# A change to a kernel

A Trainium2 kernel in raw Bass. Each change is traced through the code before it is run; then its result is given, and at the end why.

## The inputs

From the reference program:

~~~python
kernel_name = 'mk_dlrm_tower_d1_rec_r8_e8f7d6'
~~~

The reference program's inputs, by name, type and shape:

~~~text
dense_ctx: float32 [2048, 16]
ids: int32 [2048, 26]
tbl_0: float32 [1250, 32]
tbl_1: float32 [125000, 32]
tbl_2: float32 [1000, 32]
tbl_3: float32 [1250, 32]
tbl_4: float32 [1250, 32]
tbl_5: float32 [12500, 32]
tbl_6: float32 [12500, 32]
tbl_7: float32 [1250, 32]
tbl_8: float32 [125000, 32]
tbl_9: float32 [1250, 32]
tbl_10: float32 [1000, 32]
tbl_11: float32 [1250, 32]
tbl_12: float32 [12500, 32]
tbl_13: float32 [125000, 32]
tbl_14: float32 [1250, 32]
tbl_15: float32 [12500, 32]
tbl_16: float32 [1250, 32]
tbl_17: float32 [1250, 32]
tbl_18: float32 [125000, 32]
tbl_19: float32 [125000, 32]
tbl_20: float32 [1250, 32]
tbl_21: float32 [12500, 32]
tbl_22: float32 [12500, 32]
tbl_23: float32 [1250, 32]
tbl_24: float32 [1250, 32]
tbl_25: float32 [1250, 32]
W_top1: float32 [272, 512]
b_top1: float32 [512]
W_top2: float32 [512, 256]
b_top2: float32 [256]
W_top3: float32 [256, 1]
L0_rec_W1: float32 [128, 26, 26]
L0_rec_b1: float32 [128]
L0_rec_W2: float32 [128, 128, 26]
L0_rec_b2: float32 [128]
~~~

## The kernel

This version passes the check below. Parts that the changes do not touch are left out, as marked.

~~~python
from contextlib import ExitStack
import concourse.bass as bass
from concourse import mybir
P = 128
BATCH, FIELDS, DIM = 2048, 26, 32
TILES = BATCH // P
QUADS = P // DIM
DENSE, HID1, HID2 = 16, 512, 256
M1, M2 = HID1 // P, HID2 // P
HOT = [20, 23, 24, 25, 2, 10]
ORDER = [f for f in range(FIELDS) if f not in HOT] + HOT
HOTS = len(HOT)
COLD = FIELDS - HOTS
HOT_P, HOT_CHUNKS = 125, 10
HOT_CHUNKS_OF = [10, 10, 10, 10, 8, 8]
ROUNDS = [range(0, 3), range(3, 6)]
PARTS = 3
FIRST_HOT = 1
STACK = [(0, 0, 0), (DENSE, 1, 0), (2 * DENSE, 2, 0), (64, 0, 1), (64 + DENSE, 1, 1), (96, 0, 2)]
STACK_ROWS = 96 + DENSE
HALF = FIELDS // 2
K0, L0, U0, V0 = 0, 4, 8, 9
GROUP_OF = [(K0, L0), (L0, U0), (U0, V0), (V0, HALF)]
BLOCK = 32
WITHIN = sum((b - a) * (b - a + 1) // 2 for a, b in GROUP_OF)
KL, KLU = (L0 - K0) * (U0 - L0), U0 - K0
# ... lines 27 to 52 stand in the diff
GR = 8
# ... lines 54 to 70 stand in the diff
        if q < b:
            return row + (q - a) * (q - a + 1) // 2, a
# ... lines 73 to 84 stand in the diff
def build(nc, ap, tables, out):
    f32, bf16, f16, i32 = mybir.dt.float32, mybir.dt.bfloat16, mybir.dt.float16, mybir.dt.int32
    ALU, ACT = mybir.AluOpType, mybir.ActivationFunctionType
    ctx = ExitStack()
    with ctx:
        def sb(name, shape, dt=f32):
            return ctx.enter_context(nc.sbuf_tensor(name, shape, dt))
        def pb(name, shape):
            return ctx.enter_context(nc.psum_tensor(name, shape, f32))
        def sem(name):
            return ctx.enter_context(nc.semaphore(name))
        idx_all = sb("idx_all", [P, TILES, FIELDS], i32)
        gathered = sb("gathered", [P, RING, FIELDS * DIM])
        et = [sb(f"et{p}", [P, DIM, COLS]) for p in range(2)]
        bd = [sb(f"bd{p}", [P, DIM, QUADS, COLS]) for p in range(2)]
# ... lines 100 to 106 stand in the diff
        h2 = sb("h2", [P, M2, P])
        y = sb("y", [1, YS, P])
        dense_t = sb("dense_t", [STACK_ROWS, BATCH], bf16)
        wt1 = sb("wt1", [P, 2, HID1])
        wt1d = sb("wt1d", [STACK_ROWS, HID1], bf16)
        wt2 = sb("wt2", [P, M1, HID2])
        small = sb("small", [P, M1 + 2 * M2 + 1])
        bt1, bt2 = small[:, 0:M1], small[:, M1:M1 + M2]
        wt3, b2c = small[:, M1 + M2:M1 + 2 * M2], small[:, M1 + 2 * M2:]
        b2k = sb("b2k", [P, 1])
        ident = sb("ident", [P, P])
        hot_table = sb("hot_table", [HOT_P, HOTS, HOT_CHUNKS, PARTS, DIM], bf16)
        one_hot = sb("one_hot", [P, HOT_CHUNKS, HOTS, P], bf16)
        row_i = sb("row_i", [HOT_P, HOT_CHUNKS], i32)
        row_no = sb("row_no", [HOT_P, HOT_CHUNKS])
# ... lines 122 to 133 stand in the diff
        tt0_mem = tt[0][:, :, :].rearrange("p s b -> p (s b)")
        wpack_t = tt0_mem[:, 0:WPACK_ALL]
        HOT_F = HOTS * HOT_CHUNKS * DIM
        hot_n = tt0_mem[0:HOT_P, WPACK_ALL:WPACK_ALL + HOT_F].rearrange("p (j c d) -> p j c d", j=HOTS, d=DIM)
        at = WPACK_ALL + HOT_F
        dense_flat = tt0_mem[:, at:at + TILES * DENSE]
        dense_n = dense_flat.rearrange("p (t f) -> p t f", f=DENSE)
        at += TILES * DENSE
        dense_part = [tt0_mem[:, at:at + TILES * DENSE].bitcast(bf16)[:, i * TILES * DENSE:(i + 1) * TILES * DENSE]
                      .rearrange("p (t f) -> p t f", f=DENSE) for i in range(2)]
        at += TILES * DENSE
        wz1_t = tt0_mem[:, at:at + 3 * P].rearrange("p (i h) -> p i h", h=P)
        assert at + 3 * P <= NSLOT * P
        wd = h1[:, :, :].rearrange("p m s -> p (m s)")[0:STACK_ROWS, :]
        dense_s = prod[1][:, :, :].rearrange("p r c -> p (r c)")[:, 0:TILES * STACK_ROWS].rearrange(
            "p (t f) -> p t f", f=STACK_ROWS)
# ... lines 150 to 157 stand in the diff
                return fold_kl[:, :, x0:x1, c0:c1]
            return fold_uv[:, :, x0 - U0:x1 - U0, c0:c1]
        ids_d = nc.dram_tensor("hot_ids_16", (TILES, HOTS * P), f16, kind="Internal").ap()
        ps_t = [pb(f"ps_t{n}", [P, 1024]) for n in range(2)]
        ps_z = pb("ps_z", [P, 512])
        ps_1 = pb("ps_1", [P, 512])
        ps_2 = pb("ps_2", [P, 512])
        ps_s = pb("ps_s", [P, 512])
        z1_ps, z2_ps = ps_z[:, 0:P], ps_z[:, P:2 * P]
        y_ps = ps_2[0:1, M2 * P:(M2 + 1) * P]
        last1_ps = [ps_t[m // 2][:, (m % 2) * 512:(m % 2) * 512 + P] for m in range(M1)]
        last2_ps = [ps_1[:, 0:P], ps_2[:, 0:P]]
# ... lines 170 to 173 left out
        cw_bank = [ps_z, ps_1, ps_2]
        s_idx, s_pack, s_w2, s_dense = sem("s_idx"), sem("s_pack"), [sem("s_w2a"), sem("s_w2b")], sem("s_dense")
        s_wz, s_hot, s_ids, s_wd, s_top = sem("s_wz"), sem("s_hot"), sem("s_ids"), sem("s_wd"), sem("s_top")
        s_ident0, s_ident, s_rows = sem("s_ident0"), sem("s_ident"), sem("s_rows")
        s_parts = sem("s_parts")
        s_ids_d = sem("s_ids_d")
        s_packed = sem("s_packed")
        s_wz_added = sem("s_wz_added")
        s_ones = sem("s_ones")
        s_prodc = sem("s_prodc")
        s_zero = sem("s_zero")
        s_own0 = sem("s_own0")
        s_dn_ps, s_dn_ev = sem("s_dn_ps"), sem("s_dn_ev")
        s_base_ps, s_base_ev = sem("s_base_ps"), sem("s_base_ev")
        s_fold = sem("s_fold")
        s_cw_ps, s_cw_ev = sem("s_cw_ps"), sem("s_cw_ev")
        s_hot_parts = sem("s_hot_parts")
        s_wparts = sem("s_wparts")
        s_b2 = sem("s_b2")
        ids_ready = [sem(f"ids_ready{p}") for p in range(2)]
        gather_done = [[sem(f"gather_done{b}{n}") for n in range(2)] for b in range(RING)]
        et_done = sem("et_done")
        one_hot_ready = [sem(f"one_hot_ready{i}") for i in range(2)]
        rows_picked = [sem(f"rows_picked{i}") for i in range(2)]
        rows_placed = [sem(f"rows_placed{i}") for i in range(2)]
        bd_ready = sem("bd_ready")
        prod_ready = [sem(f"prod_ready{h}") for h in range(2)]
        t_done = [sem(f"t_done{n}") for n in range(2)]
        t_copied = [sem(f"t_copied{n}") for n in range(2)]
        gx_ready = [sem(f"gx_ready{p}") for p in range(2)]
        z_done = sem("z_done")
        z_ready = sem("z_ready")
        top1_done, h1_ready = sem("top1_done"), sem("h1_ready")
        top2_done, h2_ready = sem("top2_done"), sem("h2_ready")
        y_done, y_ready = sem("y_done"), sem("y_ready")
        last1_done, last1_ready = sem("last1_done"), sem("last1_ready")
        last2_done, last2_ready = sem("last2_done"), sem("last2_ready")
# ... lines 211 to 223 stand in the diff
        def gathers_of(t, n):
            whole = HALF if n == 0 else HALF
            cold = HALF if n == 0 else HALF - HOTS
            return sum(whole if u < FIRST_HOT else cold for u in range(t % RING, t + 1, RING))
        block = ctx.enter_context(nc.Block())
        @block.sync
        def _(sp):
            sp.dma_start(idx_all[:, :, :], ap["idx"]).then_inc(s_idx, 16)
            sp.dma_start(wpack_all, ap["wa"]).then_inc(s_pack, 16)
            sp.dma_start(wpack_t, ap["wb"]).then_inc(s_pack, 16)
            for i in range(2):
                ds = slice(i * HALF, (i + 1) * HALF)
# ... lines 236 to 246 left out
                    wait(sp, one_hot_ready[i], hot_count(t - 2))
                sp.dma_start(ids_b[t % 2][:, :, 0:P], ids_d[t:t + 1, :].rearrange("a (j s) -> a j s", s=P)
                             .partition_broadcast(HOT_P).rearrange("p a j s -> p (a j) s")
                             ).then_inc(ids_ready[t % 2], 16)
            def move_gx(t):
                p, k = t % 2, t // 2
                sp.wait_ge(t_copied[0], GROUPS * (t + 1))
                wait(sp, z_done, t - 1)
                places = [gx[p], tt[p][:, SLOT_ONE[1], :], tt[p][:, SLOT_ONE[0], :]]
                for i, place in enumerate(places):
                    row, end = GX_FIRST[i], GX_FIRST[i] + GX[i]
                    while row < end:
# ... lines 259 to 265 stand in the diff
                sp.dma_start(out[t * P:(t + 1) * P, :].rearrange("b a -> a b"), y[:, t % YS, :]).then_inc(s_out[t % YS], 16)
            sp.wait_ge(s_hot_parts, 1)
            sp.dma_start(ids_d, ids_h[:, :]).then_inc(s_ids_d, 16)
            sp.wait_ge(s_ids_d, 16)
            spread_ids(1)
            spread_ids(2)
            for t in range(TILES):
                if t + 3 < TILES:
                    spread_ids(t + 3)
                move_gx(t)
                if t >= 3:
                    store_y(t - 3)
# ... lines 278 to 282 left out
        def _(pool):
            nc.gpsimd.memset(ident[:, :], 0.0).then_inc(s_ident0, 1)
            pool.wait_ge(s_ident0, 1)
            nc.gpsimd.affine_select(out=ident[:, :], in_=ident[:, :], compare_op=ALU.not_equal, fill=1.0, base=0,
# ... lines 287 to 291 left out
                b = t % RING
                if t == 2:
                    pool.wait_ge(s_base_ps, FIELDS)
                wait(pool, et_done, 2 * (t - RING + 1))
                for f in range(FIELDS if t < FIRST_HOT else COLD):
                    pool.indirect_dma_start(
                        out=gathered[:, b, f * DIM:(f + 1) * DIM], out_offset=None, in_=tables[f],
                        in_offset=bass.IndirectOffsetOnAxis(ap=idx_all[:, t, f:f + 1], axis=0),
                    ).then_inc(gather_done[b][f // HALF], 16)
        @block.vector
        def _(dve):
            nc.vector.memset(dense_s, 0.0).then_inc(s_parts, 1)
# ... lines 304 to 313 stand in the diff
            for row, part, _ in STACK:
                if part == 0:
                    nc.vector.tensor_copy(dense_s[:, :, row:row + DENSE], dense_part[0])
            nc.vector.tensor_tensor(dense_n, dense_n, dense_part[0], ALU.subtract).then_inc(s_parts, 1)
            dve.wait_ge(s_parts, 3)
            nc.vector.tensor_copy(dense_part[1], dense_n).then_inc(s_parts, 1)
            dve.wait_ge(s_parts, 4)
            for row, part, _ in STACK:
                if part == 1:
                    nc.vector.tensor_copy(dense_s[:, :, row:row + DENSE], dense_part[1])
            nc.vector.tensor_tensor(dense_s[:, :, 2 * DENSE:3 * DENSE], dense_n, dense_part[1], ALU.subtract
                                    ).then_inc(s_parts, 1)
# ... lines 326 to 329 left out
            dve.wait_ge(s_rows, 1)
            nc.vector.tensor_copy(row_no[:, :], row_i[:, :]).then_inc(s_hot_parts, 1)
            dve.wait_ge(s_hot, 16)
            for i in range(PARTS):
                nc.vector.tensor_copy(hot_table[:, :, :, i, :], hot_n).then_inc(s_hot_parts, 1)
                dve.wait_ge(s_hot_parts, 2 * i + 3)
                if i < PARTS - 1:
                    nc.vector.tensor_tensor(hot_n, hot_n, hot_table[:, :, :, i, :], ALU.subtract).then_inc(s_hot_parts, 1)
                    dve.wait_ge(s_hot_parts, 2 * i + 4)
            HOT_PARTS_DONE = 2 + 2 * PARTS - 1
            dve.wait_ge(s_wz, 32)
            nc.vector.tensor_tensor(wz1[:, :, :], wz1[:, :, :], wz1_t, ALU.add).then_inc(s_wz_added, 1)
# ... lines 342 to 348 stand in the diff
                for q in range(HALF):
                    row, p0 = within_row(q)
                    count = q - p0 + 1 - second
                    if count:
                        o = cb_all[:, :, :, row:row + count]
                        if second:
                            term = fold_half[:, :, q, p0:q, :].rearrange("p n y d -> p n d y")
                        else:
                            term = fold_half[:, :, p0:q + 1, q, :].rearrange("p n x d -> p n d x")
# ... lines 358 to 364 stand in the diff
                        else:
                            term = fold_half[:, n, p0:p1, q0:q1, :].rearrange("p x y d -> p d y x")
                        last = nc.vector.tensor_tensor(o, o, term, ALU.add)
                last.then_inc(s_fold, 1)
            def fold_kept(second):
                for q in range(HALF):
                    row, p0 = within_row(q)
                    g, count = group(q), q - p0 + 1 - second
                    if not count:
                        continue
                    size = GROUP_OF[g][1] - p0
                    fo = fold_own(p0, p0 + size, 0, TERMS_W[g]).rearrange("p n x (y d) -> p n x y d", y=size)
                    if second:
                        term = fo[:, :, q - p0, 0:q - p0, :].rearrange("p n y d -> p n d y")
# ... lines 379 to 401 stand in the diff
                if i == 0:
                    dve.wait_ge(ids_ready[t % 2], 16 * len(range(2 - t % 2, t + 1, 2)))
                wait(dve, rows_picked[i], hot_count(t - 1))
                fields = ROUNDS[i]
                js = slice(fields[0], fields[-1] + 1)
                for c in range(HOT_CHUNKS):
                    last = nc.vector.tensor_scalar(one_hot[0:HOT_P, c, js, :], ids_b[t % 2][:, js, 0:P],
                                                   row_no[:, c:c + 1], None, ALU.is_equal)
                last.then_inc(one_hot_ready[i], 1)
            def place_rows(t, i):
                dve.wait_ge(rows_picked[i], hot_count(t))
                fields = ROUNDS[i]
# ... lines 414 to 429 left out
            def products(t, h, n):
                e = et[t % 2][:, h * HR:(h + 1) * HR, :]
                dve.wait_ge(et_done, 2 * t + n + 1)
                if n == 0:
                    wait(dve, t_done[1], GROUPS * (t - 1) + GPH * (h + 1))
                    nc.vector.tensor_copy(prod[h][:, :, E_AT:E_AT + HALF], e[:, :, 0:HALF])
                f0 = AT_HALF[n]
                def within(q):
                    row, p0 = within_row(q)
                    at, count = BASE[n] + row, q - p0 + 1
                    return nc.vector.tensor_tensor(
                        prod[h][:, :, at:at + count], e[:, :, f0 + p0:f0 + q + 1],
                        e[:, :, f0 + q:f0 + q + 1].broadcast_to([P, HR, count]), ALU.mult)
                def across(row, q0, q1, p0, p1):
                    at, ny, nx = BASE[n] + X_AT + row, q1 - q0, p1 - p0
                    nc.vector.tensor_tensor(
                        prod[h][:, :, at:at + ny * nx].rearrange("p r (y x) -> p r y x", x=nx),
                        e[:, :, f0 + p0:f0 + p1].unsqueeze(2).broadcast_to([P, HR, ny, nx]),
                        e[:, :, f0 + q0:f0 + q1].unsqueeze(3).broadcast_to([P, HR, ny, nx]), ALU.mult)
# ... lines 449 to 464 left out
            dve.wait_ge(s_own0, 1)
# ... lines 466 to 469 left out
            dve.wait_ge(s_fold, 1)
            fold(1)
            dve.wait_ge(s_fold, 2)
            fold_kept(0)
            dve.wait_ge(s_fold, 3)
# ... lines 475 to 478 left out
            for i, (rows, left) in enumerate(((lower, lower), (lower, last_part))):
                nc.vector.tensor_copy(wt1d[rows, :], wd[rows]).then_inc(s_wparts, 1)
                dve.wait_ge(s_wparts, 2 * i + 1)
                nc.vector.tensor_tensor(wd[left], wd[left], wt1d[left, :], ALU.subtract).then_inc(s_wparts, 1)
                dve.wait_ge(s_wparts, 2 * i + 2)
            nc.vector.tensor_copy(wt1d[last_part, :], wd[last_part]).then_inc(s_wparts, 1)
            dve.wait_ge(s_cw_ps, len(CW_TURNS))
# ... lines 486 to 507 left out
        def _(act):
            act.dma_start(dense_n, ap["dense"]).then_inc(s_dense, 16)
            def copy(dst, src):
                return nc.scalar.activation(dst, src, ACT.Copy)
            def zero(p):
                return nc.scalar.activation(bd[p][:, :, :, :].rearrange("p r q s -> p r (q s)"),
                                            ident[:, 0:QUADS * COLS].unsqueeze(1).broadcast_to([P, DIM, QUADS * COLS]),
                                            ACT.Copy, scale=0.0)
            act.wait_ge(s_ident, 1)
            zero(0).then_inc(s_zero, 1)
            for i, ts in enumerate(DENSE_TURNS):
                act.wait_ge(s_dn_ps, i + 1)
                copy(dense_t[:, ts[0] * P:(ts[-1] + 1) * P],
                     dense_bank[i][0:STACK_ROWS, 0:len(ts) * P]).then_inc(s_dn_ev, 1)
            act.wait_ge(s_own0, 1)
            for x in range(FIELDS):
                n, q = x // HALF, x % HALF
# ... lines 525 to 541 stand in the diff
            act.wait_ge(s_top, 16 * 3)
            nc.scalar.mul(b2k[:, :], b2c, float(DIM)).then_inc(s_b2, 1)
            def diagonal(t, q):
                p = t % 2
                rows = slice(q * DIM, (q + 1) * DIM)
                if q == 0:
                    wait(act, t_done[1], GROUPS * (t - 1))
                    act.wait_ge(et_done, 2 * t + 2)
                    act.wait_ge(s_zero, min(t + 1, 2))
                last = copy(bd[p][rows, :, q, :], et[p][rows, :, :])
                if q == QUADS - 1:
                    last.then_inc(bd_ready, 1)
            def triples_out(t, g, n):
                p = t % 2
                if g == 0 and n == 0:
# ... lines 557 to 568 stand in the diff
                        ps_t[n][row:row + rows, :].rearrange("p (r w) -> p r w", w=RW)[:, :, 0:QUADS * COLS].rearrange(
                            "p r (q s) -> p s q r", q=QUADS)[:, c0:c0 + count, :, :])
                last.then_inc(t_copied[n], 1)
            def z_out(t):
                act.wait_ge(z_done, t + 1)
                wait(act, top1_done, t)
                copy(z[:, 0, :], z1_ps)
                if t == 0:
                    act.wait_ge(s_b2, 1)
                nc.scalar.activation(z[:, 1, :], z2_ps, ACT.Identity, bias=b2k[:, 0:1]).then_inc(z_ready, 1)
            def h1_out(t):
                act.wait_ge(top1_done, t + 1)
# ... lines 581 to 588 left out
                act.wait_ge(top2_done, t + 1)
                wait(act, y_done, t)
                for m in range(M2):
                    last = nc.scalar.activation(h2[:, m, :], ps_2[:, m * P:(m + 1) * P], ACT.Relu,
                                                bias=bt2[:, m:m + 1])
                last.then_inc(h2_ready, 1)
            def y_out(t):
                act.wait_ge(y_done, t + 1)
                wait(act, s_out[t % YS], 16 * (t // YS))
                copy(y[:, t % YS, :], last_y_ps if t == LAST else y_ps).then_inc(y_ready, 1)
            for q in range(QUADS):
                diagonal(0, q)
            for g in range(GROUPS):
                for n in range(2):
                    triples_out(0, g, n)
# ... lines 604 to 619 stand in the diff
            for s in range(1, TILES):
                if s >= 2:
                    z_out(s - 2)
                triples_out(s, 0, 0)
                triples_out(s, 0, 1)
                if s >= 2:
                    h1_out(s - 2)
                triples_out(s, 1, 0)
                if s < LAST:
                    diagonal(s + 1, 0)
                triples_out(s, 1, 1)
                if s < LAST:
# ... lines 632 to 635 left out
                if s < LAST:
# ... lines 637 to 640 left out
                if s < LAST:
# ... lines 642 to 644 left out
            z_out(LAST - 1)
            h1_out(LAST - 1)
            h2_out(LAST - 1)
            y_out(LAST - 1)
            z_out(LAST)
# ... lines 650 to 657 left out
            y_out(LAST)
        @block.tensor
        def _(pe):
            pe.wait_ge(s_ident, 1)
            pe.wait_ge(s_parts, 5)
            for i, ts in enumerate(DENSE_TURNS):
                for j, t in enumerate(ts):
                    last = nc.tensor.transpose(dense_bank[i][0:STACK_ROWS, j * P:(j + 1) * P], dense_s[:, t, :],
                                               ident[:, :])
                last.then_inc(s_dn_ps, 1)
            pe.wait_ge(s_packed, 1)
            for x in range(FIELDS):
                n, g = x // HALF, group(x % HALF)
                if x % HALF == 0:
                    pe.wait_ge(s_w2[n], 16)
# ... lines 673 to 679 stand in the diff
            pe.wait_ge(s_base_ev, FIELDS)
            def triples(t, g, n):
                p, h = t % 2, g // GPH
                if g % GPH == 0 and n == 0:
                    if h == 0:
                        pe.wait_ge(bd_ready, t + 1)
                    pe.wait_ge(prod_ready[h], t + 1)
                wait(pe, t_copied[n], GROUPS * t + g)
                for j in range(GR):
                    r = g * GR + j
                    last = nc.tensor.matmul(
                        ps_t[n][0:ROWS[n], j * RW:j * RW + QUADS * COLS],
                        prod[h][:, r - h * HR, BASE[n]:BASE[n] + ROWS[n]],
                        bd[p][:, r, :, :].rearrange("p q s -> p (q s)"), start=True, stop=True)
                last.then_inc(t_done[n], 1)
            def pick_rows(t, i):
                pe.wait_ge(one_hot_ready[i], hot_count(t))
                wait(pe, rows_placed[1 - i], hot_count(t) - (1 - i))
                for jj, j in enumerate(ROUNDS[i]):
                    chunks = HOT_CHUNKS_OF[j]
                    for c in range(chunks):
                        last = nc.tensor.matmul(ps_s[:, jj * PARTS * DIM:(jj + 1) * PARTS * DIM],
                                                one_hot[0:HOT_P, c, j, :],
                                                hot_table[:, j, c, :, :].rearrange("p i d -> p (i d)"),
                                                start=(c == 0), stop=(c == chunks - 1))
                last.then_inc(rows_picked[i], 1)
            def z2_part(t, lo, hi):
                p = t % 2
                if lo == 0:
                    for n in range(2):
# ... lines 710 to 717 stand in the diff
                if t == 0:
                    pe.wait_ge(s_wz_added, 1)
                pe.wait_ge(gx_ready[p], MOVED * (t // 2 + 1))
                nc.tensor.matmul(z1_ps, wz1[:, 2, :], gx[p][:, :], start=True, stop=False)
                for n in range(2):
                    last = nc.tensor.matmul(z1_ps, wz1[0:Z1_ROWS[n], n, :], tt[p][0:Z1_ROWS[n], SLOT_ONE[n], :],
                                            start=False, stop=(n == 1))
                last.then_inc(z_done, 1)
            def top1(t):
                if t == 0:
                    pe.wait_ge(s_wparts, 5)
# ... lines 729 to 743 left out
                    for c in range(M1):
                        last = nc.tensor.matmul(ps_2[:, m * P:(m + 1) * P], wt2[:, c, m * P:(m + 1) * P], h1[:, c, :],
                                                start=(c == 0), stop=(c == M1 - 1))
                last.then_inc(top2_done, 1)
            def top3(t):
                pe.wait_ge(h2_ready, t + 1)
                for c in range(M2):
                    last = nc.tensor.matmul(y_ps, wt3[:, c:c + 1], h2[:, c, :], start=(c == 0), stop=(c == M2 - 1))
                last.then_inc(y_done, 1)
            pe.wait_ge(s_prodc, 1)
            for g in range(GROUPS):
# ... lines 755 to 766 stand in the diff
                pick_rows(1, i)
            for i in range(2):
                pick_rows(2, i)
            pe.wait_ge(s_cw_ev, len(CW_TURNS))
            for s in range(1, TILES):
                hot = s + 2 < TILES
                triples(s, 0, 0)
                triples(s, 0, 1)
                if s >= 2:
# ... lines 776 to 806 stand in the diff
                                 start=True, stop=False)
            pe.wait_ge(z_ready, TILES)
            for m in range(M1):
                cols = slice(m * P, (m + 1) * P)
                nc.tensor.matmul(last1_ps[m], wt1[:, 0, cols], z[:, 0, :], start=False, stop=False)
                nc.tensor.matmul(last1_ps[m], wt1[:, 1, cols], z[:, 1, :], start=False, stop=True
                                 ).then_inc(last1_done, 1)
            pe.wait_ge(h1_ready, LAST)
            pe.wait_ge(h2_ready, LAST)
            pe.wait_ge(y_ready, LAST)
            for m in range(M2):
# ... lines 818 to 823 left out
            for i in range(2):
                pe.wait_ge(rows_placed[i], hot_count(LAST))
# ... lines 826 to 830 left out
ONE, ZERO = FIELDS * FIELDS, FIELDS * FIELDS + 1
def packed_terms():
    import numpy as np
    w1q = np.arange(FIELDS * FIELDS).reshape(FIELDS, FIELDS)
    w1z = np.full(PAIRS, ZERO)
    for n in range(2):
        f0 = n * HALF
        for q in range(HALF):
            row, p0 = within_row(q)
            at = BASE[n] + row
            w1z[at:at + q - p0 + 1] = w1q[f0 + q, f0 + p0:f0 + q + 1]
        for row, (q0, q1), (p0, p1) in CROSS:
            at = BASE[n] + X_AT + row
            w1z[at:at + (q1 - q0) * (p1 - p0)] = w1q[f0 + q0:f0 + q1, f0 + p0:f0 + p1].reshape(-1)
    w1z[ONE_AT] = ONE
    w1x = w1q[HALF:, 0:HALF].reshape(-1)
# ... lines 847 to 854 stand in the diff
    packs = [[np.full(WPACK[n][i], ZERO) for i in range(2)] for n in range(2)]
    for n in range(2):
        own, other = (slice(m * HALF, (m + 1) * HALF) for m in (n, 1 - n))
        f0 = n * HALF
        def terms(w, at, ys, ds, width=None, place=0):
            (y0, y1), (d0, d1) = ys, ds
            width = width or d1 - d0
            w[at:at + (y1 - y0) * width].reshape(y1 - y0, width)[:, place:place + d1 - d0] = \
# ... lines 863 to 869 stand in the diff
            if g < 2:
                at = terms(w, at, GROUP_OF[1 - g], (U0, HALF))
                at = terms(w, at, (U0, V0), (V0, HALF))
            elif g == 2:
                at = terms(w, at, (K0, U0), (V0, HALF))
            if g >= 2:
# ... lines 876 to 885 stand in the diff
    order = np.array(ORDER)
    terms, z_rows = packed_terms()
    w1 = inputs["L0_rec_W1"][:, order][:, :, order]
    rest = [inputs["L0_rec_b1"][:, None], np.zeros((P, 1), np.float32)]
    once = np.concatenate([w1.reshape(P, FIELDS * FIELDS), *rest], axis=1)
    turned = np.concatenate([w1.transpose(0, 2, 1).reshape(P, FIELDS * FIELDS), *rest], axis=1)
    def second(codes):
        single = (codes >= ONE) | (codes % (FIELDS + 1) == 0)
        return np.where(single, ZERO, codes)
    ids = inputs["ids"].reshape(TILES, P, FIELDS)
    arrays = {
        "idx": ids[:, :, order].transpose(1, 0, 2),
        "hot_ids": ids[:, :, HOT].transpose(0, 2, 1).reshape(TILES, HOTS * P),
        "dense": inputs["dense_ctx"].reshape(TILES, P, DENSE).transpose(1, 0, 2),
        "wa": once[:, terms], "wb": turned[:, second(terms)],
        "za": once[:, z_rows].transpose(2, 1, 0), "zb": turned[:, second(z_rows)].transpose(2, 1, 0),
        "w2t": inputs["L0_rec_W2"][:, :, order].transpose(1, 2, 0),
        "wt1": inputs["W_top1"][0:2 * P].reshape(2, P, HID1).transpose(1, 0, 2),
        "wt2": inputs["W_top2"].reshape(M1, P, HID2).transpose(1, 0, 2),
    }
    hot = np.zeros((HOT_P, HOTS, HOT_CHUNKS, DIM), np.float32)
    for j, f in enumerate(HOT):
        chunks = HOT_CHUNKS_OF[j]
        hot[:, j, 0:chunks] = inputs[f"tbl_{f}"].reshape(chunks, HOT_P, DIM).transpose(1, 0, 2)
    arrays["hot"] = hot
    wd = np.zeros((STACK_ROWS, HID1), np.float32)
    for row, _, _ in STACK:
        wd[row:row + DENSE] = inputs["W_top1"][2 * P:]
    arrays["wd"] = wd
    arrays["small"] = np.concatenate([inputs["b_top1"].reshape(M1, P).T, inputs["b_top2"].reshape(M2, P).T,
                                      inputs["W_top3"].reshape(M2, P).T, inputs["L0_rec_b2"][:, None]], axis=1)
# ... lines 917 to 932 left out
~~~

## The check

Each version is built for the chip and then run in the instruction-level simulator with its race detector on. The run must end, and the outputs must be finite and agree with the reference within bounds. A version can fail by a data race, a semaphore race, a deadlock, NaN or inf, wrong values, a read of memory that it has not written, or a refusal by the build. The simulator fills memory that was never written with NaN and refuses most reads of bytes that still belong to an earlier tile.

## Change 1, to the kernel above

~~~diff
--- before.py
+++ after.py
@@ -27,26 +27,30 @@
 KEPT = KL + KLU
 ACROSS = HALF * (HALF + 1) // 2 - WITHIN
 ONE_AT, X_AT = WITHIN, BLOCK
-E_AT = BLOCK + ACROSS
+NONE_AT = BLOCK + ACROSS
+E_AT = 3 * BLOCK
 ROWS = [E_AT + HALF, E_AT]
 BASE = [0, ROWS[0]]
 PAIRS = ROWS[0] + ROWS[1]
 COLS = FIELDS + 1
 C_ONE, C_B = HALF, HALF + 1
 AT_HALF = [0, C_B]
-OWN_BLOCKS = HALF + HALF - U0
-OWN_SLOTS = OWN_BLOCKS // 2
 S_0, S_1, S_OWN = 0, HALF + 1, 2 * (HALF + 1)
-NSLOT = S_OWN + OWN_SLOTS
+OWN_SLOTS = 3
+OWN_BLOCKS = 2 * OWN_SLOTS
+OWN_FIRST = OWN_BLOCKS - (HALF - U0)
+S_E = S_OWN + OWN_SLOTS
+NSLOT = S_E + HALF
 SLOT_ONE = [S_0, S_1 + HALF]
+N_PIECES = 2 * HALF + OWN_SLOTS
 TERMS_W = [(b - a) * (HALF - (b - a)) for a, b in GROUP_OF]
 TERMS_X = [(U0 - L0) * (HALF - U0) + HALF - V0, (L0 - K0) * (HALF - U0) + HALF - V0, KLU * (HALF - V0), 0]
 TERMS = [w + x for w, x in zip(TERMS_W, TERMS_X)]
 SPEC = [TERMS[0], TERMS[1], TERMS[2] + KEPT, TERMS[3] + KEPT]
-AT_OWN = [ROWS[1], ROWS[0]]
-AT_FH = [c + WITHIN for c in AT_OWN]
-COMMON = [c + HALF * HALF for c in AT_FH]
-WPACK = [[SPEC[g] + COMMON[n] + SPEC[g + 1] for g in (0, 2)] for n in range(2)]
+AT_OWN = E_AT
+AT_FH = AT_OWN + WITHIN
+COMMON = AT_FH + HALF * HALF
+WPACK = [[SPEC[g] + COMMON + SPEC[g + 1] for g in (0, 2)] for n in range(2)]
 WPACK_AT = [[0, WPACK[0][0]], [sum(WPACK[0]), sum(WPACK[0]) + WPACK[1][0]]]
 WPACK_ALL = sum(WPACK[0]) + sum(WPACK[1])
 HR = DIM // 2
@@ -54,17 +58,17 @@
 GROUPS = DIM // GR
 GPH = GROUPS // 2
 RW = 512 // 4
-GX = [P, 2 + 2 * HALF, HALF]
-GX_AT = [0, ROWS[1], ROWS[0]]
+GX = [P, BLOCK, HALF * HALF - P - BLOCK]
+GX_AT = [0, E_AT, E_AT]
 GX_FIRST = [0, GX[0], GX[0] + GX[1]]
-Z1_ROWS = [ROWS[0] + GX[2], ROWS[1] + GX[1]]
+Z1_ROWS = [E_AT + GX[2], E_AT + GX[1]]
 RING = 5
 YS = 4
 CROSS = [(0, (L0, U0), (K0, L0)), (KL, (U0, V0), (K0, U0)), (KEPT, (V0, HALF), (K0, V0))]
 def group(q):
     return [g for g, (a, b) in enumerate(GROUP_OF) if a <= q < b][0]
 def bank_columns(n, g):
-    return (SPEC[g], 0) if g % 2 == 0 else (0, COMMON[n])
+    return (SPEC[g], 0) if g % 2 == 0 else (0, COMMON)
 def within_row(q):
     row = 0
     for a, b in GROUP_OF:
@@ -73,12 +77,7 @@
         row += (b - a) * (b - a + 1) // 2
 def others(g):
     a, b = GROUP_OF[g]
-    cut = [(0, a, 0), (b, OWN_SLOTS, a), (max(b, OWN_SLOTS), HALF, max(b, OWN_SLOTS) - (b - a))]
-    if a >= OWN_SLOTS:
-        cut = [(0, a, 0)]
-    return [r for r in cut if r[0] < r[1]]
-def own_block(n, i):
-    return i % OWN_SLOTS, 2 * n + i // OWN_SLOTS
+    return [r for r in ((0, a, 0), (b, HALF, a)) if r[0] < r[1]]
 def wait(engine, sem, count):
     if count > 0:
         engine.wait_ge(sem, count)
@@ -100,7 +99,7 @@
         prod = [sb(f"prod{h}", [P, HR, PAIRS]) for h in range(2)]
         tt = [sb(f"tt{p}", [P, NSLOT, P]) for p in range(2)]
         gx = [sb(f"gx{p}", [P, P]) for p in range(2)]
-        cw = sb("cw", [P, 2 * HALF + OWN_SLOTS, P])
+        cw = sb("cw", [P, N_PIECES, P])
         wz1 = sb("wz1", [P, 3, P])
         z = sb("z", [P, 2, P])
         h1 = sb("h1", [P, M1, P])
@@ -122,12 +121,11 @@
         ids_i = sb("ids_i", [TILES, HOTS * P], i32)
         ids_h = sb("ids_h", [TILES, HOTS * P], f16)
         ids_b = [sb(f"ids_b{p}", [HOT_P, HOTS, P + 2], f16) for p in range(2)]
-        cb_own = sb("cb_own", [P, OWN_SLOTS, QUADS, BLOCK])
+        cb_own = sb("cb_own", [P, 2, OWN_BLOCKS, BLOCK])
         uv_mem = sb("uv_mem", [P, 2 * (HALF - U0) * max(TERMS[2:])])
         oh_mem = one_hot[:, :, :, :].rearrange("p c j s -> p (c j s)").bitcast(f32)
-        cb_all = oh_mem[:, 0:2 * HALF * ROWS[0]].rearrange("p (n d c) -> p n d c", n=2, d=HALF)
-        cb = [cb_all[:, n, :, 0:ROWS[n]] for n in range(2)]
-        cb_own_flat = cb_own[:, :, :, :].rearrange("p s i c -> p s (i c)")
+        cb_all = oh_mem[:, 0:2 * HALF * P].rearrange("p (n d c) -> p n d c", n=2, d=HALF)
+        cb_own_pieces = cb_own[:, :, :, :].rearrange("p n (i s) c -> p s (n i) c", s=OWN_SLOTS)
         w2t = bd[1][:, :, :, :].rearrange("p r q s -> p (r q s)")[:, 0:P * FIELDS].rearrange("p (d h) -> p d h", h=P)
         wpack_all = gathered[:, 2:5, :].rearrange("p b f -> p (b f)")[:, 0:WPACK_ALL]
         wpack = [[wpack_all[:, WPACK_AT[n][i]:WPACK_AT[n][i] + WPACK[n][i]] for i in range(2)] for n in range(2)]
@@ -150,8 +148,8 @@
         H3, STRIPE, STRIPE_UV = HALF ** 3, max(TERMS), max(TERMS[2:])
         fold_mem = tt[1][:, :, :].rearrange("p s b -> p (s b)")
         fold_half = fold_mem[:, 0:2 * H3].rearrange("p (n x y d) -> p n x y d", n=2, x=HALF, y=HALF)
-        fold_kl = cw[:, 2 * HALF:, :].rearrange("p s h -> p (s h)")[:, 0:2 * U0 * STRIPE].rearrange(
-            "p (n x c) -> p n x c", n=2, x=U0)
+        fold_kl = fold_mem[:, 2 * H3:2 * H3 + 2 * U0 * STRIPE].rearrange("p (n x c) -> p n x c", n=2, x=U0)
+        assert 2 * H3 + 2 * U0 * STRIPE <= NSLOT * P
         fold_uv = uv_mem[:, :].rearrange("p (n x c) -> p n x c", n=2, x=HALF - U0)
         def fold_own(x0, x1, c0, c1):
             if x0 < U0:
@@ -211,13 +209,9 @@
         s_out = [sem(f"s_out{i}") for i in range(YS)]
         MOVED = 16 * (HALF + 1)
         DENSE_TURNS = [range(t, t + 4) for t in range(0, TILES, 4)]
-        pieces = [(cb[0], d, ROWS[0], S_0 + 1 + d) for d in range(HALF)]
-        pieces += [(cb[1], d, ROWS[1], S_1 + d) for d in range(HALF)]
-        pieces += [(cb_own_flat, i, P, S_OWN + i) for i in range(OWN_SLOTS)]
-        N_PIECES = len(pieces)
-        CW_TURNS = [range(*r) for r in ((0, 3), (3, 6), (6, 9), (9, 13), (13, 16), (16, 19), (19, 22), (22, 25), (25, 26),
-                                        (26, 29), (29, 32), (32, 35))]
-        OWN_TURN = 9
+        pieces = [(cb_all[:, n, d, :], (S_0 + 1, S_1)[n] + d) for n in range(2) for d in range(HALF)]
+        pieces += [(cb_own_pieces[:, i, :, :], S_OWN + i) for i in range(OWN_SLOTS)]
+        CW_TURNS = [range(c, min(c + 4, N_PIECES)) for c in range(0, N_PIECES, 4)]
         LAST = TILES - 1
         def hot_count(t):
             return t - FIRST_HOT + 1
@@ -259,7 +253,7 @@
                         d, a = row // HALF, row % HALF
                         count, at = min(HALF - a, end - row), GX_AT[i] + row - GX_FIRST[i]
                         sp.dma_start(place[at:at + count, :],
-                                     tt[p][E_AT + a:E_AT + a + count, S_0 + 1 + d, :]).then_inc(gx_ready[p], 16)
+                                     tt[p][E_AT + a:E_AT + a + count, S_E + d, :]).then_inc(gx_ready[p], 16)
                         row += count
             def store_y(t):
                 sp.wait_ge(y_ready, t + 1)
@@ -304,10 +298,8 @@
             for p in range(2):
                 last = nc.vector.memset(et[p][:, :, C_ONE:C_ONE + 1], 1.0)
             last.then_inc(s_ones, 1)
-            nc.vector.memset(cb_own[:, :, :, WITHIN:], 0.0)
-            slot = own_block(0, HALF)[0]
-            nc.vector.memset(cb_own[:, slot:, 1::2, KEPT:WITHIN], 0.0)
-            nc.vector.memset(cb_own[:, slot:slot + V0 - U0, 1::2, KL:KEPT], 0.0).then_inc(s_own0, 1)
+            nc.vector.memset(cb_all[:, :, :, AT_OWN + WITHIN:], 0.0)
+            nc.vector.memset(cb_own[:, :, :, :], 0.0).then_inc(s_own0, 1)
             dve.wait_ge(s_dense, 16)
             nc.vector.tensor_copy(dense_part[0], dense_n).then_inc(s_parts, 1)
             dve.wait_ge(s_parts, 2)
@@ -342,7 +334,8 @@
             dve.wait_ge(s_dn_ps, len(DENSE_TURNS))
             for h in range(2):
                 for n in range(2):
-                    at = BASE[n] + ONE_AT
+                    at, none = BASE[n] + ONE_AT, BASE[n] + NONE_AT
+                    nc.vector.memset(prod[h][:, :, none:none + E_AT - NONE_AT], 0.0)
                     last = nc.vector.memset(prod[h][:, :, at:at + 1], 1.0)
             last.then_inc(s_prodc, 1)
             def fold(second):
@@ -358,7 +351,7 @@
                         nc.vector.tensor_tensor(o, o, term, ALU.add)
                 for row, (q0, q1), (p0, p1) in CROSS:
                     for n in range(2):
-                        o = cb[n][:, :, X_AT + row:X_AT + row + (q1 - q0) * (p1 - p0)].rearrange(
+                        o = cb_all[:, n, :, X_AT + row:X_AT + row + (q1 - q0) * (p1 - p0)].rearrange(
                             "p d (y x) -> p d y x", x=p1 - p0)
                         if second:
                             term = fold_half[:, n, q0:q1, p0:p1, :].rearrange("p x y d -> p d x y")
@@ -379,23 +372,21 @@
                     else:
                         term = fo[:, :, 0:q - p0 + 1, q - p0, :].rearrange("p n x d -> p n d x")
                     for d0, d1, place in others(g):
-                        slot, i = own_block(0, d0)
-                        o = cb_own[:, slot:slot + d1 - d0, i::2, row:row + count].rearrange("p s n c -> p n s c")
+                        o = cb_all[:, :, d0:d1, AT_OWN + row:AT_OWN + row + count]
                         nc.vector.tensor_tensor(o, o, term[:, :, place:place + d1 - d0, :], ALU.add)
                 xs, ys = (GROUP_OF[1], GROUP_OF[0]) if second else (GROUP_OF[0], GROUP_OF[1])
                 at = TERMS_W[int(second)]
-                slot = own_block(0, HALF)[0]
                 for n in range(2):
-                    term = fold_own(*xs, at, at + (ys[1] - ys[0]) * (HALF - U0))[:, n, :, :].rearrange(
+                    term = fold_own(*xs, at, at + (ys[1] - ys[0]) * (HALF - U0))[:, 1 - n, :, :].rearrange(
                         "p x (y d) -> p x y d", d=HALF - U0).rearrange(
                             "p x y d -> p d x y" if second else "p x y d -> p d y x")
-                    o = cb_own[:, slot:, own_block(n, HALF)[1], 0:KL].rearrange("p d (y x) -> p d y x", x=L0 - K0)
+                    o = cb_own[:, n, OWN_FIRST:, 0:KL].rearrange("p d (y x) -> p d y x", x=L0 - K0)
                     nc.vector.tensor_tensor(o, o, term, ALU.add)
                 if second:
                     term = fold_own(U0, V0, TERMS_W[2], TERMS[2]).rearrange("p n x (y d) -> p n (x d) y", d=HALF - V0)
                 else:
                     term = fold_own(K0, U0, TERMS[0] - (HALF - V0), TERMS[0]).rearrange("p n x d -> p n d x")
-                o = cb_own[:, slot + V0 - U0:, 1::2, KL:KEPT].rearrange("p s n c -> p n s c")
+                o = cb_own[:, :, OWN_FIRST + V0 - U0:, KL:KEPT]
                 last = nc.vector.tensor_tensor(o, o, term, ALU.add)
                 last.then_inc(s_fold, 1)
             def one_hots(t, i):
@@ -525,17 +516,14 @@
                 g = group(q)
                 bank, (common, spec) = base_bank[x % 8], bank_columns(n, g)
                 act.wait_ge(s_base_ps, x + 1)
-                copy(cb[1 - n][:, q, :], bank[:, common:common + ROWS[1 - n]])
-                slot, i = own_block(n, q)
-                copy(cb_own[:, slot, i, 0:WITHIN], bank[:, common + AT_OWN[n]:common + AT_FH[n]])
+                copy(cb_all[:, 1 - n, q, 0:AT_FH], bank[:, common:common + AT_FH])
                 copy(fold_half[:, n, q, :, :].rearrange("p y d -> p (y d)"),
-                     bank[:, common + AT_FH[n]:common + COMMON[n]])
+                     bank[:, common + AT_FH:common + COMMON])
                 if g >= 2:
                     kept = KL if g == 2 else KEPT
                     at = spec + TERMS[g]
-                    slot, i = own_block(n, HALF + q - U0)
-                    copy(cb_own[:, slot, i, 0:kept], bank[:, at:at + kept])
-                copy(fold_own(q, q + 1, 0, TERMS[g])[:, n, :, :].rearrange("p x c -> p (x c)"),
+                    copy(cb_own[:, n, OWN_FIRST + q - U0, 0:kept], bank[:, at:at + kept])
+                copy(fold_own(q, q + 1, 0, TERMS[g])[:, 1 - n, :, :].rearrange("p x c -> p (x c)"),
                      bank[:, spec:spec + TERMS[g]]).then_inc(s_base_ev, 1)
             act.wait_ge(s_base_ps, FIELDS)
             zero(1).then_inc(s_zero, 1)
@@ -557,12 +545,13 @@
                     wait(act, z_done, t - 1)
                 act.wait_ge(t_done[n], GROUPS * t + g + 1)
                 samples = slice(g * GR, (g + 1) * GR)
-                c, low, high = n * C_B, 2 * n * BLOCK, (2 * n + 1) * BLOCK
-                left = HALF - OWN_SLOTS
-                parts = [(0, ROWS[n], 0, (S_0, S_1)[n], (C_ONE, 0)[n], HALF + 1),
-                         (0, BLOCK, low, S_OWN, c, OWN_SLOTS),
-                         (0, BLOCK, high, S_OWN, c + OWN_SLOTS, left),
-                         (X_AT, BLOCK, high, S_OWN + left, c + U0, HALF - U0)]
+                c, own = n * C_B, 2 * n * BLOCK
+                parts = [(0, E_AT, 0, (S_0, S_1)[n], (C_ONE, 0)[n], HALF + 1),
+                         (0, BLOCK, E_AT, (S_1, S_0 + 1)[n], c, HALF),
+                         (X_AT, BLOCK, own, S_OWN, c + U0 - OWN_FIRST, OWN_SLOTS),
+                         (X_AT, BLOCK, own + BLOCK, S_OWN, c + U0 - OWN_FIRST + OWN_SLOTS, OWN_SLOTS)]
+                if n == 0:
+                    parts.append((E_AT, HALF, E_AT, S_E, C_B, HALF))
                 for row, rows, at, s0, c0, count in parts:
                     last = copy(
                         tt[p][at:at + rows, s0:s0 + count, :].rearrange("p s (q r) -> p s q r", q=QUADS)[:, :, :, samples],
@@ -604,16 +593,8 @@
             for i, turn_pieces in enumerate(CW_TURNS):
                 act.wait_ge(s_cw_ps, i + 1)
                 bank = cw_bank[i % 3]
-                runs = []
-                for j, c in enumerate(turn_pieces):
-                    if runs and pieces[runs[-1][0]][2] == pieces[c][2]:
-                        runs[-1][2] += 1
-                    else:
-                        runs.append([c, j, 1])
-                for c, j, count in runs:
-                    rows = pieces[c][2]
-                    last = copy(cw[0:rows, c:c + count, :].rearrange("p s h -> p (s h)"),
-                                bank[0:rows, j * P:(j + count) * P])
+                last = copy(cw[:, turn_pieces[0]:turn_pieces[-1] + 1, :].rearrange("p s h -> p (s h)"),
+                            bank[:, 0:len(turn_pieces) * P])
                 last.then_inc(s_cw_ev, 1)
             for q in range(QUADS):
                 diagonal(1, q)
@@ -673,7 +654,7 @@
                 if x < 4:
                     pe.wait_ge(s_dn_ev, x + 1)
                 wait(pe, s_base_ev, x - 7)
-                width = SPEC[g] + COMMON[n]
+                width = SPEC[g] + COMMON
                 at = 0 if g % 2 == 0 else SPEC[g - 1]
                 nc.tensor.matmul(base_bank[x % 8][:, 0:width], w2t[:, x, :], wpack[n][g // 2][:, at:at + width],
                                  start=True, stop=True).then_inc(s_base_ps, 1)
@@ -710,8 +691,7 @@
                         pe.wait_ge(t_copied[n], GROUPS * (t + 1))
                     wait(pe, z_ready, t)
                 for i in range(lo, hi):
-                    _, _, rows, s = pieces[i]
-                    nc.tensor.matmul(z2_ps, cw[0:rows, i, :], tt[p][0:rows, s, :],
+                    nc.tensor.matmul(z2_ps, cw[:, i, :], tt[p][:, pieces[i][1], :],
                                      start=(i == 0), stop=(i == N_PIECES - 1))
             def z1_part(t):
                 p = t % 2
@@ -755,12 +735,11 @@
                 for n in range(2):
                     triples(0, g, n)
             for i, turn_pieces in enumerate(CW_TURNS):
-                pe.wait_ge(s_fold, 2 if i < OWN_TURN else 4)
+                pe.wait_ge(s_fold, 4)
                 wait(pe, s_cw_ev, i - 2)
                 bank = cw_bank[i % 3]
                 for j, c in enumerate(turn_pieces):
-                    src, d, rows, _ = pieces[c]
-                    last = nc.tensor.transpose(bank[0:rows, j * P:(j + 1) * P], src[:, d, :], ident[:, :])
+                    last = nc.tensor.transpose(bank[:, j * P:(j + 1) * P], pieces[c][0], ident[:, :])
                 last.then_inc(s_cw_ps, 1)
             pe.wait_ge(s_hot_parts, 7)
             for i in range(2):
@@ -776,31 +755,31 @@
                     top1(s - 2)
                 z2_part(s - 1, 0, 4)
                 triples(s, 1, 0)
-                z2_part(s - 1, 4, 12)
+                z2_part(s - 1, 4, 10)
                 triples(s, 1, 1)
-                z2_part(s - 1, 12, 18)
+                z2_part(s - 1, 10, 15)
                 triples(s, 2, 0)
                 if s >= 2:
                     top2(s - 2)
                 if hot:
                     pick_rows(s + 2, 0)
                 triples(s, 2, 1)
-                z2_part(s - 1, 18, 26)
+                z2_part(s - 1, 15, 22)
                 if s >= 2:
                     top3(s - 2)
                 triples(s, 3, 0)
                 if hot:
                     pick_rows(s + 2, 1)
                 triples(s, 3, 1)
-                z2_part(s - 1, 26, N_PIECES)
+                z2_part(s - 1, 22, N_PIECES)
                 z1_part(s - 1)
             z2_part(LAST, 0, 4)
             top1(LAST - 1)
-            z2_part(LAST, 4, 16)
+            z2_part(LAST, 4, 14)
             top2(LAST - 1)
-            z2_part(LAST, 16, 26)
+            z2_part(LAST, 14, 22)
             top3(LAST - 1)
-            z2_part(LAST, 26, N_PIECES)
+            z2_part(LAST, 22, N_PIECES)
             z1_part(LAST)
             for m in range(M1):
                 nc.tensor.matmul(last1_ps[m], wt1d[:, m * P:(m + 1) * P], dense_t[:, LAST * P:],
@@ -847,8 +826,8 @@
     z_rows = np.full((3, P), ZERO)
     for n in range(2):
         first = GX_FIRST[2 - n]
-        z_rows[n, 0:ROWS[n]] = w1z[BASE[n]:BASE[n] + ROWS[n]]
-        z_rows[n, ROWS[n]:Z1_ROWS[n]] = w1x[first:first + GX[2 - n]]
+        z_rows[n, 0:E_AT] = w1z[BASE[n]:BASE[n] + E_AT]
+        z_rows[n, E_AT:Z1_ROWS[n]] = w1x[first:first + GX[2 - n]]
     z_rows[2, 0:GX[0]] = w1x[0:GX[0]]
     w1p = w1z.copy()
     w1p[BASE[1] + ONE_AT] = ONE
@@ -863,7 +842,7 @@
                 w1q[f0 + y0:f0 + y1, f0 + d0:f0 + d1]
             return at + (y1 - y0) * width
         for g, (a, b) in enumerate(GROUP_OF):
-            w, at = packs[n][g // 2], 0 if g % 2 == 0 else SPEC[g - 1] + COMMON[n]
+            w, at = packs[n][g // 2], 0 if g % 2 == 0 else SPEC[g - 1] + COMMON
             for d0, d1, place in others(g):
                 end = terms(w, at, (a, b), (d0, d1), HALF - (b - a), place)
             at = end
@@ -876,10 +855,10 @@
                 x = BASE[n] + X_AT
                 w[at:at + KEPT] = w1z[x:x + KEPT]
         for i in range(2):
-            w = packs[n][i][SPEC[2 * i]:SPEC[2 * i] + COMMON[n]]
-            w[AT_OWN[n]:AT_FH[n]] = w1z[BASE[n]:BASE[n] + WITHIN]
-            w[AT_FH[n]:COMMON[n]] = w1q[own, other].reshape(-1)
-            w[0:ROWS[1 - n]] = w1p[BASE[1 - n]:BASE[1 - n] + ROWS[1 - n]]
+            w = packs[n][i][SPEC[2 * i]:SPEC[2 * i] + COMMON]
+            w[AT_OWN:AT_FH] = w1z[BASE[n]:BASE[n] + WITHIN]
+            w[AT_FH:COMMON] = w1q[own, other].reshape(-1)
+            w[0:E_AT] = w1p[BASE[1 - n]:BASE[1 - n] + E_AT]
     return np.concatenate([packs[n][i] for n in range(2) for i in range(2)]), z_rows
 def laid_out(inputs):
     import numpy as np
~~~

### Trace

1. Hunks in order.
- Constants: `NONE_AT`, `E_AT = 3 * BLOCK`, `ROWS`, `OWN_SLOTS = 3`, `S_E`, `NSLOT`, `COMMON`, `WPACK`.
- `GX`, `GX_AT`, `Z1_ROWS`: how the 169 moved rows are split over `gx`, `tt` slot 27 and `tt` slot 0.
- `others` gives plain ranges; `own_block` goes.
- `cw`, `cb_own`, `cb_all` are resized; `cb_own_pieces` is a new view.
- `fold_kl` moves from `cw` into `tt[1]`.
- `pieces` and `CW_TURNS` become 29 pieces in 8 turns; `OWN_TURN` goes.
- `move_gx` reads slot `S_E + d`.
- Vector: new memsets in `cb_all`, `cb_own`, `prod`; fold targets change.
- Scalar: base copies, `fold_own` index `1 - n`, `triples_out` parts, `cw` copies.
- Tensor: base width, wait on `s_fold` 4, piece matmuls on all 128 partitions, new interleaving.
- Host: packing of `z_rows` and `packs`.

2. Constants by hand. WITHIN = 10+10+1+10 = 31, ACROSS = 60, NONE_AT = 92, E_AT = 96, ROWS = [109, 96], BASE = [0, 109], PAIRS = 205. S_1 = 14, S_OWN = 28, S_E = 31, NSLOT = 44, N_PIECES = 29. TERMS = [60, 60, 44, 36], SPEC = [60, 60, 68, 60], AT_FH = 127, COMMON = 296. The widest base matmul is 68+296 = 364 columns, under the 512 of one bank. WPACK_ALL = 416+424+416+424 = 1680, inside the 2496 floats of `gathered[:, 2:5]`.

3. Does space hold? `tt` grows 7168 bytes and `prod` 1024; `cw` and `cb_own` shrink 3072 each. Net growth is 2048. The declared SBUF tensors add up to about 199,560 bytes per partition against roughly 212,992 usable. In `tt0_mem` the overlay ends at 1680+1920+256+256+384 = 4496, under 5632. `fold_kl` ends at 4394+960 = 5354, under 5632. `cb_all` takes 3328 of 3840 floats.

4. Is `fold_kl` in `tt[1]` overwritten early? `tt[1]` is first filled by `triples_out(1, ...)`, issued after the `cw` copies. Those wait on `s_cw_ps`, whose transposes come after `pe.wait_ge(s_fold, 4)`, which the last `fold_kept` raises. Closed. The later wait for all turns also makes no visible cycle: the folds depend on base copies, not on turns.

5. Are all 128 rows of each piece's slot written? Slots 1 to 13: rows 0 to 95 from n = 0, rows 96 to 127 from n = 1. Slots 14 to 26: the mirror. Slots 28 to 30: rows 0–31 and 32–63 from n = 0, 64–95 and 96–127 from n = 1. Every start is 0, 32, 64 or 96. PSUM rows 92 to 95 are products of the memset `NONE_AT` columns, ordered by `s_prodc`. The memset column 127 of `cb_all` is ordered before the transposes by `s_fold`. These close.

6. Is the operand `cb_own_pieces[:, i, :, :]` legal? `(n i)` merges, stride 96 and count 4, then 32 contiguous elements, so the transpose input is three-dimensional with 128 elements per partition. The Trainium skill (SBUF page) takes partitions from dim 0 and lets later dims be element steps along the partition. Whether the builder's transpose accepts that shape is not printed, so a small residue stays.

7. How many moves does `move_gx` now issue? GX = [128, 32, 9], GX_FIRST = [0, 128, 160]. The loop uses `count = min(HALF - a, end - row)`.
- i = 0, rows 0 to 127: d = 0 to 8 give nine DMAs, then d = 9 from row 117 gives 11 rows: ten DMAs.
- i = 1, rows 128 to 159: row 128 is d = 9, a = 11, two rows; d = 10 and 11 give 13 each; row 156 is d = 12, four rows: four DMAs.
- i = 2, row 160: d = 12, a = 4, nine rows: one DMA.
The total is 15, each with `.then_inc(gx_ready[p], 16)`, so 240 per tile.

8. What does the reader expect? `MOVED = 16 * (HALF + 1)` stays at 224, and `z1_part` does `pe.wait_ge(gx_ready[p], MOVED * (t // 2 + 1))`. The earlier split, 128, 28 and 13, put its second boundary at 156 = 12 * 13, between two values of d, so only the cut at 128 added a DMA: 14 DMAs, 224 exactly. Now 160 cuts d = 12 as well.

9. Does something else order the fifteenth DMA? For t = 0 the wait is 224 out of 240. The other waits before `z1_part(0)` cover `t_copied` and earlier results, not this DMA's completion. The matmuls read all of `gx[0]` and the `SLOT_ONE` rows through 127 and 104. The Trainium skill (DMA page) says DMAs on one queue do not complete in order and that two in flight sharing a semaphore can fill each other's count. Any mixture of engine increments reaching 224 satisfies the wait while one move is outstanding. At t = 2 the wait is 448 of 480; at t = 14, 1792 of 1920, where the surplus from earlier tiles can pass it with several moves still in flight. So different increments can meet the wait, and the read of the moved rows is also unordered.

10. Do the fold indices agree? The scalar engine stores half n's terms as `fold_own(...)[:, 1 - n, ...]`, while half n's kept coefficients go to `cb_own[:, n, ...]`. `cb_all` is indexed by `1 - n` too, so that addition matches, and the KL loop reads `[:, 1 - n]` into `cb_own[:, n]`. The final addition has `o = cb_own[:, :, OWN_FIRST + V0 - U0:, KL:KEPT]` and a term in `p n` order with no swap. Half 0 thus receives half 1's terms and the reverse, in both calls of `fold_kept`. This is 8 by 4 coefficients per half, a lasting error in values seen only at the output comparison.

11. The remaining changes are brief. The z2 split bounds 0, 4, 10, 15, 22, 29 and, for the last tile, 0, 4, 14, 22, 29 cover every piece once. Z1_ROWS = [105, 128] matches the `z_rows` packing, and slot 31 + d rows 96 to 108 are filled from n = 0 with columns 14 to 26, as `move_gx` reads them.

12. Weighing. Two faults stand: the short count on `gx_ready`, met at the first `z1_part`, and the swapped halves in the last fold addition, certain but visible only in the final values. The race detector would meet the first during the run. The wait of 224 against 15 unordered DMAs is in essence a wait that different increments can satisfy, with the data race as its companion. The forecast is a semaphore race.

Verdict before the run: it fails with a semaphore race (chance of passing: 2 in 100).

### Result

The version was refused by the build.

~~~text
AssertionError: matmul: the stationary operand (lhsT) lowers to [[384, 128], [96, 4], [1, 32]], which must be a [K, M] pattern with exactly one free dimension (got 3 dims including the partition dim); slice or rearrange lhsT so its free dims merge (the compiler back end: "RHS AP can only have one free dimension")
  line 909, in kernel: build(nc, ap, [ap[t] for t in TABLES], out)
  line 640, in build: @block.tensor
  line 742, in _: last = nc.tensor.transpose(bank[:, j * P:(j + 1) * P], pieces[c][0], ident[:, :])
~~~

## Trying a fix

The message refuses the stationary operand `[[384, 128], [96, 4], [1, 32]]`. `cb_own` has 2 * 6 * 32 = 384 elements per partition. In `cb_own_pieces`, blocks of one piece lie `OWN_SLOTS * BLOCK` = 96 apart, so four runs of 32 cannot merge into 128. The changed `cb_own` declaration brings this; step 6 left it as a doubt. Each piece must be one run or one even step. Slot-major storage supplies that and leaves `triples_out` alone; a staging copy would need space and ordering. Block b goes to slot b % 3, quarter 2n + b // 3, so the setup additions are split there. Steps 7 to 9 hold: 15 moves need 240, not the 224 of `MOVED`. Step 10 holds: the last addition must read half `1 - n`.

~~~diff
--- before.py
+++ after.py
@@ -122,9 +122,9 @@
         ids_h = sb("ids_h", [TILES, HOTS * P], f16)
         ids_b = [sb(f"ids_b{p}", [HOT_P, HOTS, P + 2], f16) for p in range(2)]
-        cb_own = sb("cb_own", [P, 2, OWN_BLOCKS, BLOCK])
+        cb_own = sb("cb_own", [P, OWN_SLOTS, QUADS, BLOCK])
         uv_mem = sb("uv_mem", [P, 2 * (HALF - U0) * max(TERMS[2:])])
         oh_mem = one_hot[:, :, :, :].rearrange("p c j s -> p (c j s)").bitcast(f32)
         cb_all = oh_mem[:, 0:2 * HALF * P].rearrange("p (n d c) -> p n d c", n=2, d=HALF)
-        cb_own_pieces = cb_own[:, :, :, :].rearrange("p n (i s) c -> p s (n i) c", s=OWN_SLOTS)
+        cb_own_pieces = cb_own[:, :, :, :].rearrange("p s i c -> p s (i c)")
         w2t = bd[1][:, :, :, :].rearrange("p r q s -> p (r q s)")[:, 0:P * FIELDS].rearrange("p (d h) -> p d h", h=P)
         wpack_all = gathered[:, 2:5, :].rearrange("p b f -> p (b f)")[:, 0:WPACK_ALL]
@@ -208,8 +208,8 @@
         last2_done, last2_ready = sem("last2_done"), sem("last2_ready")
         s_out = [sem(f"s_out{i}") for i in range(YS)]
-        MOVED = 16 * (HALF + 1)
+        MOVED = 16 * (HALF + 2)
         DENSE_TURNS = [range(t, t + 4) for t in range(0, TILES, 4)]
         pieces = [(cb_all[:, n, d, :], (S_0 + 1, S_1)[n] + d) for n in range(2) for d in range(HALF)]
-        pieces += [(cb_own_pieces[:, i, :, :], S_OWN + i) for i in range(OWN_SLOTS)]
+        pieces += [(cb_own_pieces[:, i, :], S_OWN + i) for i in range(OWN_SLOTS)]
         CW_TURNS = [range(c, min(c + 4, N_PIECES)) for c in range(0, N_PIECES, 4)]
         LAST = TILES - 1
@@ -381,12 +381,20 @@
                         "p x (y d) -> p x y d", d=HALF - U0).rearrange(
                             "p x y d -> p d x y" if second else "p x y d -> p d y x")
-                    o = cb_own[:, n, OWN_FIRST:, 0:KL].rearrange("p d (y x) -> p d y x", x=L0 - K0)
-                    nc.vector.tensor_tensor(o, o, term, ALU.add)
+                    for i in range(2):
+                        s0 = max(OWN_FIRST - i * OWN_SLOTS, 0)
+                        d0 = i * OWN_SLOTS + s0 - OWN_FIRST
+                        o = cb_own[:, s0:, 2 * n + i, 0:KL].rearrange("p d (y x) -> p d y x", x=L0 - K0)
+                        nc.vector.tensor_tensor(o, o, term[:, d0:d0 + OWN_SLOTS - s0, :, :], ALU.add)
                 if second:
                     term = fold_own(U0, V0, TERMS_W[2], TERMS[2]).rearrange("p n x (y d) -> p n (x d) y", d=HALF - V0)
                 else:
                     term = fold_own(K0, U0, TERMS[0] - (HALF - V0), TERMS[0]).rearrange("p n x d -> p n d x")
-                o = cb_own[:, :, OWN_FIRST + V0 - U0:, KL:KEPT]
-                last = nc.vector.tensor_tensor(o, o, term, ALU.add)
+                first = OWN_FIRST + V0 - U0
+                for n in range(2):
+                    for i in range(2):
+                        s0 = max(first - i * OWN_SLOTS, 0)
+                        d0 = i * OWN_SLOTS + s0 - first
+                        o = cb_own[:, s0:, 2 * n + i, KL:KEPT]
+                        last = nc.vector.tensor_tensor(o, o, term[:, 1 - n, d0:d0 + OWN_SLOTS - s0, :], ALU.add)
                 last.then_inc(s_fold, 1)
             def one_hots(t, i):
@@ -523,5 +531,6 @@
                     kept = KL if g == 2 else KEPT
                     at = spec + TERMS[g]
-                    copy(cb_own[:, n, OWN_FIRST + q - U0, 0:kept], bank[:, at:at + kept])
+                    own = OWN_FIRST + q - U0
+                    copy(cb_own[:, own % OWN_SLOTS, 2 * n + own // OWN_SLOTS, 0:kept], bank[:, at:at + kept])
                 copy(fold_own(q, q + 1, 0, TERMS[g])[:, 1 - n, :, :].rearrange("p x c -> p (x c)"),
                      bank[:, spec:spec + TERMS[g]]).then_inc(s_base_ev, 1)
~~~

Each own piece is now one run of 128 elements, in the row order that `triples_out` writes. The split additions cover 2 + 3 and 1 + 3 blocks, all disjoint, and the last of them still raises `s_fold`. `cb_own` keeps its 384 floats. The full count of 240 orders every move before `z1_part`, and the halves match. The left-out lines and the tight SBUF total are the remaining risks, and a pass is likely. Chance of passing: 80 in 100.

The patched version passed the check.

The pass bears out the slot-major layout: each own piece is now one run of 128, and the build accepts the transposes. This cures the fault and keeps the 29 pieces, the 8 turns and `triples_out`. It gives up the half-major `cb_own` of the change and some single additions in `fold_kept`: those into columns `0:KL` are now split by block row, and the last one by half and block row. No run tested the `MOVED` or `1 - n` hunk alone; the count could instead be mended at `GX`. The patched version was not run on a chip.

## Why change 1 failed

The rule that decides the case comes from the message: the stationary operand of a matmul must have exactly one free dimension. A transpose takes its data as that operand, so a piece must be one run or one even step.

Before the change, `cb_own` was `[P, OWN_SLOTS, QUADS, BLOCK]`, and `cb_own_flat` merged `(i c)` into one run of 128 per slot.

On a chip. The build refuses this version, so no program exists and nothing reaches a chip.

The trace in hindsight. Step 6 went wrong. It derived the steps and counts of the piece correctly, then left "a small residue" and checked only the SBUF partition rule. It never asked which matmul operand this was. The Trainium skill's TensorE page gives a transpose as `in.T @ identity` and a matmul as `lhsT.T @ rhs`, so the data is the stationary operand. The one-free-dimension limit itself is in the message, but the removed `cb_own_flat` with its `(i c)` merge pointed at the shape as the thing to settle.

Step 12 then dropped the residue and ranked only run-time faults, though a refusal by the build comes before any of them.

Steps 7 to 10 recount correctly: 15 moves against a `MOVED` for 14, and swapped halves in the last fold addition. The refused version never ran, so neither showed. The patched version has neither: `MOVED` is `16 * (HALF + 2)`, and the last addition reads `term[:, 1 - n, ...]`.

To carry over. When a change re-lays a buffer that a matmul takes as its stationary operand, write out that operand's steps and counts and check that the free dimensions merge into one; the data of a TensorE transpose is such an operand. Settle this before ranking run-time faults.
